# A change to a kernel

A Trainium2 kernel in raw Bass. Each change is traced through the code before it is run; then its result is given, and at the end why.

## The inputs

From the reference program:

~~~python
kernel_name = 'mk_early_fusion_embed_d2_tok_img1024_r4_03e2ab'
~~~

The reference program's inputs, by name, type and shape:

~~~text
x: float32 [16, 256, 256, 1]
x_txt: int32 [16, 32]
L0_tok_Wa: float32 [1024, 1]
L0_tok_ba: float32 [1]
L0_tok_Wd1: float32 [3072, 3]
L0_tok_bd1: float32 [3]
L0_tok_Wd2: float32 [12288, 3]
L0_tok_bd2: float32 [3]
L0_tok_Wd3: float32 [49152, 3]
L0_tok_bd3: float32 [3]
L0_txt_weight: float32 [50257, 256]
L0_txt_lora_A: float32 [50257, 8]
L0_txt_lora_B: float32 [8, 256]
L0_attn_Wq: float32 [256, 1024]
L0_attn_bq: float32 [1024]
L0_attn_Wk: float32 [256, 1024]
L0_attn_bk: float32 [1024]
L0_attn_Wv: float32 [256, 1024]
L0_attn_bv: float32 [1024]
L0_attn_Wo: float32 [1024, 256]
L0_attn_bo: float32 [256]
L0_ffn_g1: float32 [256]
L0_ffn_Wq: float32 [256, 256]
L0_ffn_Wdkv: float32 [256, 128]
L0_ffn_Wuk: float32 [128, 256]
L0_ffn_Wuv: float32 [128, 256]
L0_ffn_Wo: float32 [256, 256]
L0_ffn_g2: float32 [256]
L0_ffn_gate_w: float32 [256, 8]
L0_ffn_w1: float32 [8, 256, 512]
L0_ffn_w2: float32 [8, 512, 256]
L1_attn_U: float32 [256, 32]
L1_ffn_gate_w: float32 [256, 16]
L1_ffn_gate_b: float32 [16]
L1_ffn_ew1: float32 [16, 256, 512]
L1_ffn_ew3: float32 [16, 256, 512]
L1_ffn_ew2: float32 [16, 512, 256]
L1_ffn_sw1: float32 [2, 256, 512]
L1_ffn_sw3: float32 [2, 256, 512]
L1_ffn_sw2: float32 [2, 512, 256]
~~~

## The kernel

This version passes the check below. Parts that the changes do not touch are left out, as marked.

~~~python
from contextlib import ExitStack
import concourse.bass as bass
import numpy as np
from concourse import mybir
ALU = mybir.AluOpType
ACT = mybir.ActivationFunctionType
AX = mybir.AxisListType
F32 = mybir.dt.float32
F32R = mybir.dt.float32r
BF16 = mybir.dt.bfloat16
I32 = mybir.dt.int32
B, IMG, TXT, D = 16, 256, 32, 256
S = IMG + TXT
TR = 96
NJ = S // TR
NT = B * NJ
NTOK = B * S
KD = D // 128
LN_EPS, RMS_EPS = 1e-5, 1e-6
BANK = 512
NEG = -1e30
class Tally:
    def __init__(self, sem, per, ahead=0):
        self.sem, self.per, self.ahead = sem, per, ahead
    def now(self, b, n):
        assert isinstance(b, int) or self.ahead + n > 0
        return b * self.per + (self.ahead + n)
    def before(self, b, n):
        assert self.ahead + n > self.per
        return b * self.per + (self.ahead + n - self.per)
# ... lines 31 to 36 left out
        self.eng, self.sem, self.n = eng, sem, 0
# ... lines 38 to 42 left out
    def __init__(self, eng, sem, per, ahead=0):
# ... lines 44 to 53 left out
def slot(b, j=None):
    return bass.ds(b * NJ, NJ) if j is None else bass.ds(b * NJ + j, 1)
# ... lines 56 to 59 left out
def split_high(act, to, src):
    return act.activation(to, src, ACT.Copy)
# ... lines 62 to 69 left out
def stage_front(nc, A, keep, sem, sb, pb):
    ident = keep["ident"]
    h0 = keep["h0"]
    NI = B // 4
# ... lines 74 to 112 left out
    h0_img = h0.rearrange("(b s) d -> b s d", b=B)
    with nc.Block() as block:
# ... lines 115 to 146 left out
        def _(pool):
# ... lines 148 to 159 left out
            for q in range(4):
                rows = bass.IndirectOffsetOnAxis(ap=tok_id[:, q:q + 1], axis=0)
                pool.indirect_dma_start(lora[:, q], None, A["L0_txt_lora_A"], rows).then_inc(lora_in, 16)
                pool.indirect_dma_start(text[:, q], None, A["L0_txt_weight"], rows).then_inc(text_in, 16)
# ... lines 164 to 181 left out
        def _(dve):
            ch = Chain(dve, fdve)
            def analyse(src, rows, cols, lv, t):
                n = rows * cols // 2
                lo = low[:, 0:n].rearrange("p (r c) -> p r c", r=rows)
                hi = high[:, 0:n].rearrange("p (r c) -> p r c", r=rows)
                dve.tensor_tensor(lo, src[:, :, 0::2], src[:, :, 1::2], ALU.add)
                ch.link(dve.tensor_tensor(hi, src[:, :, 0::2], src[:, :, 1::2], ALU.subtract))
                to = [a.rearrange("p (r c) -> p r c", r=rows // 2)
# ... lines 191 to 218 left out
            ch.link(dve.tensor_tensor(z[:, :, :], p_sum[:, 0:NI * 10].rearrange("p (t n) -> p t n", n=10),
                                      bias[:, :].unsqueeze(1).to_broadcast([128, NI, 10]), ALU.add))
            bands = z[:, :, 0:9].rearrange("p t (l k) -> p t l k", k=3)
            ch.link(dve.tensor_reduce(zm[:, :, :], bands, AX.X, ALU.max))
            for t in range(NI):
                last = dve.tensor_tensor(z[:, t, 0:9].rearrange("p (l k) -> p l k", k=3),
                                         z[:, t, 0:9].rearrange("p (l k) -> p l k", k=3),
                                         zm[:, t].unsqueeze(2).to_broadcast([128, 3, 3]), ALU.subtract)
# ... lines 227 to 240 left out
            def synthesise(src, lv, t, dst, cols):
                n = 512 >> 2 * lv
                rows = n // cols
                v3 = lambda a: a.rearrange("p (r c) -> p r c", r=rows)
# ... lines 245 to 271 left out
class Heads:
    def __init__(self, nc, sem, sb, pb, name, n_heads, lead, pack, causal, split, use, ring):
        self.nh, self.lead, self.pack, self.causal, self.split, self.use, self.ring = n_heads, lead, pack, causal, split, use, ring
        self.gw = 128 // pack
        self.prob = sb(name + "_prob", [TR, 2, NJ, S], F32)
        self.prob_t = sb(name + "_prob_t", [TR, 2, 2 if split else 1, NJ, S], F32R if split else F32)
# ... lines 278 to 281 left out
        self.p_t = [self.p_t_all[:, kt] for kt in range(NJ)]
# ... lines 283 to 286 left out
        self.exp_done = Tally(sem(name + "_exp_done"), NJ * n)
# ... lines 288 to 293 left out
        self.weighted = Tally(sem(name + "_weighted"), n)
# ... lines 295 to 310 left out
    def pe_turn(self, pe, b, hd, ident):
        wait(pe, self.copied, b, self.na * hd)
        wait(pe, self.copied2, b, hd)
        for j in range(NJ):
            wait(pe, self.scaled, b, NJ * hd + j + 1)
            for kt in range(j + 1 if self.causal else NJ):
                mm = pe.transpose(self.p_t[kt][:, TR * j:TR * j + TR],
                                  self.prob[:, hd % 2, j, TR * kt:TR * kt + TR], ident[0:TR, 0:TR])
        mm.then_inc(self.turned.sem, 1)
    def pe_values(self, pe, b, hd, v):
        if hd % self.pack == 0:
            wait(pe, self.heads_out, b, hd // self.pack)
        at = self.gw * (hd % self.pack)
        for kt in range(NJ):
            n0 = TR * kt if self.causal else 0
            p = tuple(self.prob_t[:, hd % 2, part, kt, n0:S] for part in range(2 if self.split else 1))
            if kt == 0 and not self.split:
                wait(pe, self.copied, b, 2 * hd + 2)
            if kt == (0 if self.split else 2):
                wait(pe, self.copied2, b, hd + 1)
            if self.split:
                mm = matmul3(pe, self.p_o[:, n0:S], v(hd, kt), p, kt == 0 and hd % self.pack == 0,
                             kt == NJ - 1 and hd % self.pack == self.pack - 1)
            else:
                mm = pe.matmul(self.p_o[at:at + self.gw, n0:S], v(hd, kt), p[0], start=kt == 0, stop=kt == NJ - 1)
        mm.then_inc(self.weighted.sem, 1)
# ... lines 337 to 347 left out
    def act_exps(self, act, b, hd):
        wait(act, self.turned, b, hd - 1)
        for j in range(NJ):
# ... lines 351 to 353 left out
            act.activation(self.prob[:, hd % 2, j, 0:n], self.ring[u % len(self.ring)][0:TR, 0:n], ACT.Exp,
                           bias=self.neg_max[:, hd % 2, j:j + 1], accum_out=self.row_sum[:, hd % 2, j:j + 1])\
               .then_inc(self.exp_done.sem, 1)
    def act_scale(self, act, b, hd):
        wait(act, self.inv_done, b, hd + 1)
        for j in range(NJ):
            wait(act, self.exp_done, b, NJ * hd + j + 1)
            p = self.prob[:, hd % 2, j, 0:self.keys(j)]
            act.activation(p, p, ACT.Copy, scale=self.inv_sum[:, hd % 2, j:j + 1]).then_inc(self.scaled.sem, 1)
    def copies(self, eng, b, hd):
        wait(eng, self.turned, b, hd + 1)
        wait(eng, self.weighted, b, hd - 1)
    def act_copies(self, act, b, hd):
        self.copies(act, b, hd)
        if self.split:
            split_high(act, self.prob_t[:, hd % 2, 0], self.p_t_all[:, :, 0:S]).then_inc(self.copied.sem, 1)
            return
        for kt in range(self.na):
            n0 = TR * kt if self.causal else 0
            act.activation(self.prob_t[:, hd % 2, 0, kt, n0:S], self.p_t[kt][:, n0:S], ACT.Copy).then_inc(self.copied.sem, 1)
# ... lines 374 to 390 left out
    def dve_inverse(self, dve, b, hd):
        wait(dve, self.exp_done, b, NJ * hd + NJ)
# ... lines 393 to 400 left out
    def dve_copy(self, dve, b, hd):
        self.copies(dve, b, hd)
        if self.split:
            wait(dve, self.copied, b, hd + 1)
            split_low(dve, self.prob_t[:, hd % 2, 1], self.p_t_all[:, :, 0:S], self.prob_t[:, hd % 2, 0]).then_inc(self.copied2.sem, 1)
            return
        n0 = 2 * TR if self.causal else 0
        dve.tensor_copy(self.prob_t[:, hd % 2, 0, 2, n0:S], self.p_t[2][:, n0:S]).then_inc(self.copied2.sem, 1)
    def dve_out(self, dve, b, hd, out):
        if hd % self.pack == self.pack - 1:
            to, bias = out(hd // self.pack)
            wait(dve, self.weighted, b, hd + 1)
# ... lines 413 to 484 left out
def at_first(tally, n):
    return n
def at_turn(b):
    return lambda tally, n: tally.now(b, n)
def stage_attention(nc, A, keep, sem, sb, pb):
# ... lines 490 to 492 left out
    KE = E // 128
# ... lines 494 to 502 left out
    xn = sb("xn", [TR, NJ, D], F32)
# ... lines 504 to 530 left out
    h_done = Tally(sem("h_done"), 2 * KE, 2 * KE)
    empties = {"q": lambda m: (q_low, m + 1), "k": lambda m: (k_low, m + 1), "v": lambda m: (v_low, m + 1),
               "s": lambda hd, j: (heads.exp_done, NJ * hd + j + 1), "o": lambda m, i: (h_done, 2 * m + i + 1),
# ... lines 534 to 541 left out
    turned_x = Tally(sem("turned_x"), KD, KD)
    xn_done = Tally(sem("xn_done"), NJ, NJ)
# ... lines 544 to 553 left out
    with nc.Block() as block:
# ... lines 555 to 577 left out
        def _(pool):
# ... lines 579 to 584 left out
            norm.pool_inverse(pool, eps, minus_half, at_first)
            with pool.Fori(0, B) as b:
                norm.pool_inverse(pool, eps, minus_half, at_turn(b))
        @block.scalar
        def _(act):
            for i, (name, w, k, scale) in enumerate(raws):
                act.wait_ge(raw_in[i % 2], 16 * (i // 2 + 1))
                act.activation(w[:, 0, k], raw[:, i % 2], ACT.Copy, scale=scale).then_inc(raw_high, 1)
            act.wait_ge(w_in, 16 * 5)
            act.activation(bq[:, :], bq[:, :], ACT.Copy, scale=HD ** -0.5).then_inc(bq_done, 1)
            act.wait_ge(bq_done, 1)
            act.wait_ge(q_zeroed, 1)
            def x_parts(at):
                for k in range(KD):
                    act.wait_ge(turned_x.sem, at(turned_x, k + 1))
# ... lines 600 to 611 left out
            def v_parts(m):
                def parts(act, b):
                    wait(act, v_full, b, m + 1)
                    wait(act, heads.weighted, b, 2 * m - 2)
# ... lines 616 to 619 left out
            x_parts(at_first)
# ... lines 621 to 625 left out
            extra[X_AT] = join(extra[X_AT], lambda act, b: x_parts(at_turn(b)))
            with act.Fori(0, B) as b:
                heads.act_steps(act, b, extra)
        @block.tensor
        def _(pe):
            parts = lambda t, *at: tuple(t[(slice(None), p, *at)] for p in range(2))
            def turn_x(at, claim):
                pe.wait_ge(xn_done.sem, at(xn_done, NJ))
                for k in range(KD):
                    if claim:
                        claim(at_use("x", k))
                    for j in range(NJ):
                        mm = pe.transpose(ring.bank(at_use("x", k))[:, TR * j:TR * j + TR], xn[:, j, 128 * k:128 * k + 128],
                                          ident[0:TR, 0:TR])
                    mm.then_inc(turned_x.sem, 1)
# ... lines 641 to 663 left out
            turn_x(at_first, None)
# ... lines 665 to 675 left out
            def values(b):
                def parts(hd, kt):
                    if hd % 2 == 0 and kt == 0:
                        wait(pe, v_low, b, hd // 2 + 1)
                    return tuple(v[:, hd // 2 % 2, p, kt, hd % 2:hd % 2 + 2] for p in range(2))
# ... lines 681 to 703 left out
            wait(pe, heads.exp_done, -1, NJ * (NH + LEAD + 1))
            for t in (q_low, k_low, v_low):
                wait(pe, t, -1, KE + LEAD // 2 + 1)
            extra[X_AT] = join(extra[X_AT], lambda pe, b: turn_x(at_turn(b), lambda u: ring.claim(pe, b, u)))
            with pe.Fori(0, B) as b:
# ... lines 709 to 712 left out
        def _(dve):
            dve.wait_ge(h_in[0], 16)
            dve.sem_inc(h_done.sem, h_done.ahead)
            def prepare(tile, at):
                norm.dve_stats(dve, tile, at)
                norm.dve_apply(dve, tile, lambda j: xn[:, j:j + 1], at, xn_done)
# ... lines 719 to 735 left out
            prepare(lambda j: h[:, j:j + 1], at_first)
# ... lines 737 to 747 left out
            x_parts(at_first)
# ... lines 749 to 759 left out
            def add(m):
                def parts(dve, b):
                    wait(dve, h_done, b, 2 * m)
                    for i, tiles in enumerate(halves):
# ... lines 764 to 767 left out
                        dve.tensor_tensor(to, part, to, ALU.add).then_inc(h_done.sem, 1)
                return parts
            next_tile = lambda b: lambda j: h[:, slot(b + 1, j)]
# ... lines 771 to 776 left out
            extra[X_AT] = join(extra[X_AT], lambda dve, b: x_parts(at_turn(b)))
            late = {hd: add(m) for hd, m in out_at.items()}
            late[6] = lambda dve, b: norm.dve_stats(dve, next_tile(b), at_turn(b))
            late[8] = lambda dve, b: norm.dve_apply(dve, next_tile(b), lambda j: xn[:, j:j + 1], at_turn(b), xn_done)
            with dve.Fori(0, B) as b:
                heads.dve_steps(dve, b, out, extra, late)
def stage_latent(nc, A, keep, sem, sb, pb):
    h, rows, ident, logits = keep["h"], keep["rows"], keep["ident"], keep["logits0"]
    NH, HD, HP = 16, 16, 32
    KE = NH * HP // 128
    NE = 8
# ... lines 788 to 795 left out
    gate = sb("gate0", [128, KD, NE], F32)
# ... lines 797 to 811 left out
    c_t = sb("c_t", [128, S], F32)
# ... lines 813 to 826 left out
        for n, at in (("q", q_at), ("k", k_at), ("v", v_at)):
# ... lines 828 to 840 left out
    logits_done = Tally(sem("logits_done"), 1, 1)
    r_t_done = Tally(sem("r_t_done"), KD, KD)
    empties = {"q": lambda m: (q_done, m + 1), "k": lambda m: (k_done, m + 1), "v": lambda m: (v_done, m + 1),
               "s": lambda hd, j: (heads.exp_done, NJ * hd + j + 1), "o": lambda j: (x1_done, j + 1),
               "t": lambda k: (t_t_done, k + 1), "g": lambda _: (logits_done, 1), "c": lambda _: (c_done, 2),
# ... lines 846 to 856 left out
    xn_done = Tally(sem("lxn_done"), NJ, NJ)
# ... lines 858 to 861 left out
    h_done = Tally(sem("lh_done"), 1)
# ... lines 863 to 868 left out
    with nc.Block() as block:
        @block.sync
        def _(sp):
# ... lines 872 to 875 left out
            sp.dma_start(gate[:, :, :], rows_of(A["L0_ffn_gate_w"])).then_inc(w_in, 16)
# ... lines 877 to 883 left out
        def _(pool):
# ... lines 885 to 896 left out
            prepare(at_first)
            with pool.Fori(0, B) as b:
                prepare(at_turn(b))
# ... lines 900 to 902 left out
                pool.tensor_tensor(h[:, slot(b)], h[:, slot(b)], rows[:, slot(b)], ALU.add).then_inc(h_done.sem, 1)
                pool.wait_ge(h_done.sem, h_done.now(b, 1))
                pool.wait_ge(t_done.sem, t_done.now(b, NJ))
                pool.sem_inc(pool_seen, 1)
                pool.tensor_tensor(rows[:, slot(b)], t_rows[:, :, :], zero[:, :, :], ALU.add).then_inc(rows_done.sem, 1)
        @block.scalar
        def _(act):
# ... lines 910 to 915 left out
            def copies(n, dst, full, done, at, scale=None):
                for k in range(KD):
                    act.wait_ge(full.sem, at(full, k + 1))
                    src = ring.bank(at_use(n, k))[:, 0:S]
                    if scale is None:
                        act.activation(dst[:, k], src, ACT.Copy).then_inc(done.sem, 1)
                    else:
                        act.activation(dst[:, k], src, ACT.Identity, scale=scale[:, k:k + 1]).then_inc(done.sem, 1)
            def q_copies(m):
                def copy(act, b):
                    wait(act, q_full, b, m + 1)
                    for i in range(4):
                        r = slice(HP * i, HP * i + HP)
                        ins = act.activation(q_t[r, 4 * (m % KE) + i], ring.bank(at_use("q", m))[r, 0:S], ACT.Copy, scale=HD ** -0.5)
                    ins.then_inc(q_done.sem, 1)
                return copy
            mean_squares(lambda j: rows[:, j:j + 1], mean_sq, at_first, xn_done, sq_done)
            act.wait_ge(w_in, 16 * 11)
            copies("r", r_t, turned_r, r_t_done, at_first, g1)
# ... lines 935 to 940 left out
            late = {9: lambda act, b: mean_squares(lambda j: rows[:, slot(b + 1, j)], mean_sq, at_turn(b), xn_done, sq_done),
                    R_AT: lambda act, b: copies("r", r_t, turned_r, r_t_done, at_turn(b), g1),
                    O_AT + 1: lambda act, b: mean_squares(lambda j: rows[:, slot(b, j)], mean_sq2, at_turn(b), x1_done, sq2_done),
                    T_AT: lambda act, b: copies("t", t_t, turned_t, t_t_done, at_now(b))}
            with act.Fori(0, B) as b:
                heads.act_steps(act, b, extra, late)
        @block.tensor
        def _(pe):
            def turn(src, src_done, full, n, at, b=-1):
                pe.wait_ge(src_done.sem, at(src_done, NJ))
                for k in range(KD):
                    u = at_use(n, k)
                    if not isinstance(b, int):
                        ring.claim(pe, b, u)
                    for j in range(NJ):
                        mm = pe.transpose(ring.bank(u)[:, TR * j:TR * j + TR], src[:, j, 128 * k:128 * k + 128],
                                          ident[0:TR, 0:TR])
                    mm.then_inc(full.sem, 1)
            def claim(pe, b, u):
                if not isinstance(b, int):
                    ring.claim(pe, b, u)
                elif order[u][0] == "s":
                    wait(pe, heads.exp_done, b, NJ * order[u][1])
# ... lines 964 to 970 left out
            def project_q(m):
                def project(pe, b):
                    u = at_use("q", m)
                    claim(pe, b, u)
                    m4 = 4 * (m % KE)
                    for k in range(KD):
                        mm = pe.matmul(ring.bank(u)[:, 0:S], wq[:, k, m4:m4 + 4], r_t[:, k], start=k == 0, stop=k == KD - 1)
                    mm.then_inc(q_full.sem, 1)
                return project
            def project_k(m):
                def project(pe, b):
                    wait(pe, c_done, b, 2)
                    u = at_use("k", m)
                    claim(pe, b, u)
                    m4 = 4 * (m % KE)
                    pe.matmul(ring.bank(u)[:, 0:S], wuk[:, m4:m4 + 4], c_t[:, :], start=True, stop=True).then_inc(k_full.sem, 1)
                return project
            def project_v(m):
                def project(pe, b):
                    u = at_use("v", m)
                    claim(pe, b, u)
                    m4 = 4 * (m % KE)
                    for j in range(NJ):
                        mm = pe.matmul(ring.bank(u)[0:TR, 128 * j:128 * j + 128], c_t[:, TR * j:TR * j + TR], wuv[:, m4:m4 + 4],
                                       start=True, stop=True)
                    mm.then_inc(v_full.sem, 1)
                return project
# ... lines 998 to 1005 left out
            def router(pe, b):
# ... lines 1007 to 1009 left out
                for j in range(NJ):
                    for k in range(KD):
                        mm = pe.matmul(ring.bank(u)[0:TR, NE * j:NE * j + NE], t_t[:, k, TR * j:TR * j + TR], gate[:, k],
# ... lines 1013 to 1021 left out
            def values(b):
                def part(hd, kt):
                    if hd % 4 == 0 and kt == 0:
                        wait(pe, v_done, b, hd // 4 + 1)
                    return v[:, kt, HP * (hd % NH):HP * (hd % NH) + HP]
# ... lines 1027 to 1029 left out
            turn(xr, xr_done, turned_r, "r", at_first)
# ... lines 1031 to 1035 left out
            for m in range(KE, 2 * KE):
                for project, done in ((project_q, q_done), (project_k, k_done), (project_v, v_done)):
                    project(m)(pe, -1)
# ... lines 1039 to 1041 left out
            wait(pe, heads.exp_done, -1, NJ * (NH + LEAD + 1))
            extra = {}
            for hd in range(LEAD, NH + LEAD):
                extra[hd] = join(*[project(at[hd]) for project, at in ((project_q, q_at), (project_k, k_at), (project_v, v_at)) if hd in at])
            late = {R_AT: lambda pe, b: turn(xr, xr_done, turned_r, "r", at_turn(b), b), C_AT: project_c, O_AT: result,
                    T_AT: lambda pe, b: turn(t_rows, t_done, turned_t, "t", at_now(b), b), G_AT: router}
            with pe.Fori(0, B) as b:
                heads.pe_steps(pe, b, ring.claim, q(b), keys, values(b), ident, masks, extra, late)
        @block.vector
        def _(dve):
            dve.sem_inc(x1_done.sem, x1_done.ahead)
            dve.sem_inc(logits_done.sem, logits_done.ahead)
            def prepare(tile, row, at):
                norm.dve_stats(dve, tile, at)
                norm.dve_apply(dve, tile, row, at, xn_done)
# ... lines 1057 to 1064 left out
            prepare(lambda j: h[:, j:j + 1], lambda j: rows[:, j:j + 1], at_first)
            prepare2(lambda j: rows[:, j:j + 1], at_first)
# ... lines 1067 to 1071 left out
            def c_copy(dve, b):
                wait(dve, c_full, b, 2)
                dve.tensor_copy(c_t[:, :], ring.bank(at_use("c", 0))[:, 0:S]).then_inc(c_done.sem, 1)
# ... lines 1075 to 1086 left out
            def add(dve, b):
                for j in range(NJ):
                    dve.wait_ge(out_full.sem, out_full.now(b, j + 1))
                    to = rows[:, slot(b, j)]
                    dve.tensor_tensor(to, ring.bank(at_use("o", j))[0:TR, 0:D].unsqueeze(1), to, ALU.add).then_inc(x1_done.sem, 1)
            def routed_rows(dve, b):
                dve.wait_ge(rms2.done.sem, rms2.done.now(b, 1))
                for j in range(NJ):
                    dve.scalar_tensor_tensor(out=t_rows[:, j:j + 1], in0=rows[:, slot(b, j)], scalar=rms2.inv[:, j:j + 1],
                                             in1=g2[:, :].unsqueeze(1), op0=ALU.mult, op1=ALU.mult).then_inc(t_done.sem, 1)
            def logits_copy(dve, b):
                dve.wait_ge(gated.sem, gated.now(b, 1))
                dve.tensor_copy(logits[:, slot(b)], ring.bank(at_use("g", 0))[0:TR, 0:NJ * NE].rearrange("p (j e) -> p j e", e=NE))\
                   .then_inc(logits_done.sem, 1)
            next_tile = lambda b: lambda j: h[:, slot(b + 1, j)]
            next_row = lambda b: lambda j: rows[:, slot(b + 1, j)]
# ... lines 1103 to 1113 left out
            late = {7: lambda dve, b: norm.dve_stats(dve, next_tile(b), at_turn(b)),
                    8: lambda dve, b: norm.dve_apply(dve, next_tile(b), next_row(b), at_turn(b), xn_done),
                    10: lambda dve, b: prepare2(next_row(b), at_turn(b)),
                    O_AT: add, T_AT: routed_rows, G_AT: logits_copy}
            with dve.Fori(0, B) as b:
                heads.dve_steps(dve, b, out, extra, late)
class Routing:
    def __init__(self, sem, sb, pb, name, n_experts, slots):
# ... lines 1122 to 1137 left out
        self.slot = slots
# ... lines 1139 to 1153 left out
    def dve_top2(self, dve, ch, scores):
        wide = lambda a: a.unsqueeze(2).to_broadcast([TR, NT, self.ne])
        rank = self.rank[:, :].unsqueeze(1).to_broadcast([TR, NT, self.ne])
        for i, (src, to) in enumerate(((scores, self.first), (self.work[:, :, :], self.second))):
            if i:
                ch.link(dve.scalar_tensor_tensor(out=self.work[:, :, :], in0=self.first[:, :, :], scalar=NEG, in1=scores,
# ... lines 1160 to 1193 left out
class Experts:
    def __init__(self, nc, sem, sb, pb, name, tile_rows, turns, per_set, gated, fixed=False):
# ... lines 1196 to 1208 left out
        self.p_x = [pb(f"{name}_p_x{k}", [128, BANK], F32) for k in range(2)]
# ... lines 1210 to 1271 left out
    def pe_turn(self, pe, b, i, ident):
# ... lines 1273 to 1276 left out
        for k in range(KD):
            for j in range(3):
                mm = pe.transpose(self.p_x[k][:, self.r * j:self.r * (j + 1)], self.x[:, u, j, k::2], ident[0:self.r, 0:self.r])
        mm.then_inc(self.turned.sem, 1)
    def act_x(self, act, b, i):
        act.wait_ge(self.turned.sem, 2 if b is None else self.turned.now(b, i))
        for k in range(KD):
            split_high(act, self.x_t[:, 0, k], self.p_x[k][:, 0:self.n]).then_inc(self.x_high.sem, 1)
    def dve_x(self, dve, b, i):
        for k in range(KD):
            dve.wait_ge(self.x_high.sem, k + 1 if b is None else self.x_high.now(b, 2 * (i - 1) + k + 1))
            split_low(dve, self.x_t[:, 1, k], self.p_x[k][:, 0:self.n], self.x_t[:, 0, k]).then_inc(self.x_low.sem, 1)
# ... lines 1289 to 1312 left out
    def dve_up(self, dve, b, i, c):
        if self.gated:
            dve.wait_ge(self.act_done.sem, self.act_done.now(b, 4 * i + c + 1))
            dve.wait_ge(self.y_full.sem, self.y_full.now(b, 3 * i))
            up, gate = self.p_u[c % 2][:, 0:self.n], self.act[:, c % 2]
            dve.tensor_tensor(self.hid[:, 0, c], up, gate, ALU.mult).then_inc(self.hid_high.sem, 1)
            dve.tensor_tensor(self.prod[:, c % 2], up, gate, ALU.mult).then_inc(self.prod_done.sem, 1)
# ... lines 1320 to 1326 left out
        now = not self.fixed and i % self.per_set == 0
# ... lines 1328 to 1334 left out
        now = not self.fixed and i % self.per_set == 0
# ... lines 1336 to 1361 left out
    def dve_add(self, dve, b, i, h, factor):
        for j in range(3):
# ... lines 1364 to 1366 left out
            dve.scalar_tensor_tensor(out=to, in0=self.p_y[n % 2][0:self.r, 0:D].unsqueeze(1), scalar=factor, in1=to,
# ... lines 1368 to 1375 left out
def pool_scatter(pool, slots, rows, dram, limit, done, done_slots):
    if done_slots:
        pool.wait_ge(done_slots[0], done_slots[1])
    for t in range(NT):
        for i in range(2):
            pool.indirect_dma_start(dram, bass.IndirectOffsetOnAxis(ap=slots[:, i, t:t + 1], axis=0), rows[:, t], None,
# ... lines 1382 to 1406 left out
def stage_experts0(nc, A, keep, sem, sb, pb):
    rows, ident, logits = keep["rows"], keep["ident"], keep["logits0"]
    NE, R = 8, 128
# ... lines 1410 to 1430 left out
    with nc.Block() as block:
        @block.gpsimd
        def _(pool):
# ... lines 1434 to 1440 left out
            pool_scatter(pool, rt.slot, rows, xs, SLOTS0 - 1, scattered, (slots_done, 1))
# ... lines 1442 to 1449 left out
        def _(dve):
# ... lines 1451 to 1454 left out
            rt.dve_top2(dve, ch, logits[:, 0:NT])
# ... lines 1456 to 1459 left out
            ch.link(dve.tensor_tensor(filled[:, :, :], rt.until[:, NT - 1].unsqueeze(2).to_broadcast([128, NE, MOST]),
                                      bound[:, :].unsqueeze(1).to_broadcast([128, NE, MOST]), ALU.is_gt))
# ... lines 1462 to 1465 left out
            ch.link(dve.tensor_tensor(rt.place[:, :, :], rt.place[:, :, :],
                                      start[0:TR].unsqueeze(1).to_broadcast([TR, NT, NE]), ALU.add))
            for i, chosen in enumerate((rt.first, rt.second)):
                rt.dve_take(dve, ch, rt.place[:, :, :], chosen, rt.slot_f[:, i])
            dve.tensor_copy(rt.slot[:, :, :], rt.slot_f[:, :, :]).then_inc(slots_done, 1)
            ch.link(dve.tensor_tensor(passed[:, :, :], chunk_id[:, :].unsqueeze(2).to_broadcast([128, NC + 2, NE]),
                                      chunks_until[:, :].unsqueeze(1).to_broadcast([128, NC + 2, NE]), ALU.is_ge))
# ... lines 1473 to 1479 left out
    with ExitStack() as inner:
# ... lines 1481 to 1486 left out
        with nc.Block() as block:
            @block.sync
            def _(sp):
                ex.sp_ahead(sp)
                ex.x_load(sp, None, 0, xs[0:N].rearrange("(j p) d -> p j d", p=R))
                with sp.Fori(0, ex.turns) as b:
# ... lines 1493 to 1498 left out
            @block.gpsimd
            def _(pool):
                def load(b, s):
                    u = s % 2
                    if b is None:
                        pool.tensor_copy(w_row_now[:, 0:1], w_row[:, 0:1]).then_inc(row_copied.sem, 1)
                        pool.wait_ge(row_copied.sem, 1)
                    else:
                        pool.tensor_copy(w_row_now[:, u:u + 1], w_row[:, bass.ds(b * 2 + s, 1)]).then_inc(row_copied.sem, 1)
                        pool.wait_ge(row_copied.sem, row_copied.now(b, s))
                    for p in ex.pieces:
                        ex.raw_free(pool, b, s, p)
                        if b is not None:
                            pool.sem_inc(rseen, 1)
                        pool.indirect_dma_start(ex.raw[p][:, :], None, weights[p],
                                                bass.IndirectOffsetOnAxis(ap=w_row_now[:, u:u + 1], axis=0))\
                            .then_inc(ex.raw_in[p].sem, 16)
                load(None, 0)
                with pool.Fori(0, ex.turns) as b:
                    for s in range(1, 3):
                        load(b, s)
                for p in ex.pieces:
                    pool.wait_ge(ex.raw_in[p].sem, ex.raw_in[p].now(ex.turns, 0))
            @block.scalar
            def _(act):
                ex.act_ahead(act)
                for p in ex.pieces:
                    ex.w_high_part(act, None, 0, p)
                ex.act_x(act, None, 0)
                with act.Fori(0, ex.turns) as b:
                    for i in range(2):
                        ex.act_chunk(act, b, i)
            @block.tensor
            def _(pe):
                ex.pe_ahead(pe)
                ex.pe_turn(pe, None, 0, ident)
                with pe.Fori(0, ex.turns) as b:
                    for i in range(2):
                        ex.pe_up(pe, b, i)
                        ex.pe_turn(pe, b, i + 1, ident)
                        ex.pe_down(pe, b, i)
            @block.vector
            def _(dve):
                ex.dve_ahead(dve)
                for p in ex.pieces:
                    ex.w_low_part(dve, None, 0, p)
                ex.dve_x(dve, None, 0)
                with dve.Fori(0, ex.turns) as b:
                    for i in range(2):
                        ex.dve_chunk(dve, b, i)
                        ex.dve_out(dve, b, i)
def stage_distance(nc, A, keep, sem, sb, pb):
    h, rows, ident, logits = keep["h"], keep["rows"], keep["ident"], keep["logits1"]
    R, NE = 32, 16
    u3 = sb("u3", [128, KD, 3, R], F32)
    gate = sb("gate1", [128, KD, NE], F32)
    minus_half = sb("minus_half5", [TR, NJ], F32)
    eps = sb("ln_eps5", [TR, NJ], F32)
    zero = sb("zero5", [TR, NJ, D], F32)
    xn = sb("dxn", [TR, NJ, D], F32)
    xc = sb("dxc", [TR, NJ, D], F32)
    x_t = sb("dx_t", [128, KD, S], F32)
    c_t = sb("dc_t", [128, KD, S], F32)
    q_t = sb("dq_t", [3 * R, S], F32)
    k_t = sb("dk_t", [3 * R, S], F32)
    prob = sb("dprob", [TR, NJ, S], F32)
    prob_t = sb("dprob_t", [TR, NJ, S], F32)
    neg_max = sb("dneg_max", [TR, NJ], F32)
    row_sum = sb("drow_sum", [TR, NJ], F32)
    inv_sum = sb("dinv_sum", [TR, NJ], F32)
    p_s = [pb(f"dp_s{j}", [TR, BANK], F32) for j in range(NJ)]
    p_t = [pb(f"dp_t{j}", [TR, BANK], F32) for j in range(NJ)]
    p_x = [pb(f"dp_x{k}", [128, BANK], F32) for k in range(KD)]
    cb = Combine(sem, sb, "cb0", keep["slots0"], keep["weight0"], ahead=1)
    norm = Norm(sem, sb, "ln5", ahead=1)
    norm_c = Norm(sem, sb, "ln6", ahead=0)
    xn_done, xc_done = Tally(sem("dxn_done"), NJ, NJ), Tally(sem("dxc_done"), NJ)
    turned_x, turned_c = Tally(sem("dturned_x"), 1, 1), Tally(sem("dturned_c"), 1, 1)
    kept_x, kept_c = Tally(sem("dkept_x"), 1, 1), Tally(sem("dkept_c"), 1, 1)
    x_t_done, c_t_done = Tally(sem("dx_t_done"), KD, KD), Tally(sem("dc_t_done"), KD, KD)
# ... lines 1579 to 1585 stand in the diff
    with nc.Block() as block:
        @block.sync
        def _(sp):
            for i in range(3):
                sp.dma_start(u3[:, :, i], rows_of(A["L1_attn_U"])).then_inc(w_in, 16)
            sp.dma_start(gate[:, :, :], rows_of(A["L1_ffn_gate_w"])).then_inc(w_in, 16)
        @block.gpsimd
        def _(pool):
            pool.memset(minus_half[:, :], -0.5).then_inc(consts, 1)
            pool.memset(eps[:, :], LN_EPS).then_inc(consts, 1)
            pool.memset(zero[:, :, :], 0.0).then_inc(consts, 1)
            pool.wait_ge(consts, 5)
            pool.sem_inc(kept_c.sem, kept_c.ahead)
            def keep_rows(src, src_done, to, done, at):
                pool.wait_ge(src_done.sem, at(src_done, NJ))
                pool.sem_inc(pool_seen, 1)
                pool.tensor_tensor(to, src[:, :, :], zero[:, :, :], ALU.add).then_inc(done.sem, 1)
            cb.pool_gather(pool, 0, keep["ys"], 0)
            cb.pool_gather(pool, 1, keep["ys"], 1)
            norm.pool_inverse(pool, eps, minus_half, at_first)
            keep_rows(xn, xn_done, rows[:, 0:NJ], kept_x, at_first)
            for b in range(B):
                norm.pool_inverse(pool, eps, minus_half, at_turn(b))
                if b + 1 < B:
                    cb.pool_gather(pool, min(b + 2, B - 1), keep["ys"], b + 2)
                keep_rows(xn, xn_done, rows[:, slot(b + 1)], kept_x, at_turn(b))
                norm_c.pool_inverse(pool, eps, minus_half, at_now(b))
                keep_rows(xc, xc_done, rows[:, slot(b)], kept_c, at_now(b))
        @block.scalar
        def _(act):
            act.sem_inc(c_t_done.sem, c_t_done.ahead)
            act.sem_inc(logits_done.sem, logits_done.ahead)
            def project(at):
                act.wait_ge(turned_x.sem, at(turned_x, 1))
                for k in range(KD):
                    act.activation(x_t[:, k], p_x[k][:, 0:S], ACT.Copy).then_inc(x_t_done.sem, 1)
                act.wait_ge(y_full.sem, at(y_full, 1))
                act.activation(q_t[0:R, :], p_x[0][0:R, 0:S], ACT.Copy, scale=2.0).then_inc(y_done.sem, 1)
                act.activation(k_t[0:R, :], p_x[0][0:R, 0:S], ACT.Copy).then_inc(y_done.sem, 1)
                act.activation(q_t[R:2 * R, :], p_x[0][R:2 * R, 0:S], ACT.Square).then_inc(y_done.sem, 1)
                act.activation(k_t[2 * R:3 * R, :], p_x[0][2 * R:3 * R, 0:S], ACT.Square).then_inc(y_done.sem, 1)
            def exps(at):
                for j in range(NJ):
# ... lines 1629 to 1648 stand in the diff
            pe.sem_inc(turned_c.sem, turned_c.ahead)
            pe.sem_inc(weighted.sem, weighted.ahead)
            def turn(src, src_done, done, at):
                pe.wait_ge(src_done.sem, at(src_done, NJ))
                for k in range(KD):
                    for j in range(NJ):
                        mm = pe.transpose(p_x[k][:, TR * j:TR * j + TR], src[:, j, 128 * k:128 * k + 128], ident[0:TR, 0:TR])
                mm.then_inc(done.sem, 1)
            def project(at):
                pe.wait_ge(x_t_done.sem, at(x_t_done, KD))
                for k in range(KD):
                    mm = pe.matmul(p_x[0][0:3 * R, 0:S], u3[:, k], x_t[:, k], start=k == 0, stop=k == KD - 1)
                mm.then_inc(y_full.sem, 1)
            def scores(at):
                pe.wait_ge(y_done.sem, at(y_done, 4))
                for j in range(NJ):
                    pe.matmul(p_s[j][:, 0:S], q_t[:, TR * j:TR * j + TR], k_t[:, :], start=True, stop=True)\
# ... lines 1666 to 1697 stand in the diff
        def _(dve):
            def maxima(at):
                for j in range(NJ):
                    dve.wait_ge(scored.sem, at(scored, j + 1))
                    dve.tensor_reduce(neg_max[:, j:j + 1], p_s[j][:, 0:S], AX.X, ALU.max, negate=True)\
                       .then_inc(max_done.sem, 1)
            dve.memset(q_t[2 * R:3 * R, :], -1.0).then_inc(consts, 1)
            dve.memset(k_t[R:2 * R, :], -1.0).then_inc(consts, 1)
            cb.dve_add(dve, at_first, lambda j: h[:, j:j + 1], lambda i, j: cb.weight[:, i, j:j + 1])
            norm.dve_stats(dve, lambda j: h[:, j:j + 1], at_first)
            norm.dve_apply(dve, lambda j: h[:, j:j + 1], lambda j: xn[:, j:j + 1], at_first, xn_done)
            maxima(at_first)
            with dve.Fori(0, B) as b:
                cb.dve_add(dve, at_turn(b), lambda j: h[:, slot(b + 1, j)], lambda i, j: cb.weight[:, i, slot(b + 1, j)])
                dve.sem_inc(norm.stats_seen, 1)
                norm.dve_stats(dve, lambda j: h[:, slot(b + 1, j)], at_turn(b))
                dve.wait_ge(turned_x.sem, turned_x.before(b, 1))
                dve.wait_ge(kept_x.sem, kept_x.before(b, 1))
                norm.dve_apply(dve, lambda j: h[:, slot(b + 1, j)], lambda j: xn[:, j:j + 1], at_turn(b), xn_done)
                dve.wait_ge(exp_done.sem, exp_done.before(b, NJ))
                dve.reciprocal(inv_sum[:, :], row_sum[:, :]).then_inc(inv_done.sem, 1)
                dve.wait_ge(inv_done.sem, inv_done.now(b, 1))
                for j in range(NJ):
                    dve.wait_ge(weighted.sem, weighted.now(b, j + 1))
                    to = h[:, slot(b, j)]
                    dve.scalar_tensor_tensor(out=to, in0=p_t[j][:, 0:D].unsqueeze(1), scalar=inv_sum[:, j:j + 1], in1=to,
                                             op0=ALU.mult, op1=ALU.add).then_inc(h_done.sem, 1)
                maxima(at_turn(b))
                dve.wait_ge(h_done.sem, h_done.now(b, NJ))
                dve.sem_inc(norm_c.stats_seen, 1)
                norm_c.dve_stats(dve, lambda j: h[:, slot(b, j)], at_now(b))
                dve.wait_ge(turned_c.sem, turned_c.before(b, 1))
                dve.wait_ge(kept_c.sem, kept_c.before(b, 1))
                norm_c.dve_apply(dve, lambda j: h[:, slot(b, j)], lambda j: xc[:, j:j + 1], at_now(b), xc_done)
CAP = 720
LOWEST = -3.4028234663852886e38
def shared_expert(nc, A, keep, sem, e, pool_work, slots=None, weight=None):
    h, rows, ident = keep["h"], keep["rows"], keep["ident"]
    with ExitStack() as inner:
        sb = lambda name, shape, dt: inner.enter_context(nc.sbuf_tensor(name, shape, dt))
        pb = lambda name, shape, dt: inner.enter_context(nc.psum_tensor(name, shape, dt))
        ex = Experts(nc, sem, sb, pb, f"sh{e}", TR, B // 2, 1, True, fixed=True)
        cb = Combine(sem, sb, "cb1", slots, weight, 0) if slots is not None else None
        out_stored = sem(f"out_stored{e}")
        out = keep["out"].rearrange("b (j p) d -> p (b j) d", p=TR)
        with nc.Block() as block:
            @block.sync
            def _(sp):
                ex.x_load(sp, None, 0, rows[:, 0:NJ])
                for p, (name, k) in enumerate((("sw1", KD), ("sw3", KD), ("sw2", 4))):
                    sp.dma_start(ex.raw[p][:, :], A["L1_ffn_" + name][e].rearrange("(p k) n -> p (k n)", k=k)).then_inc(ex.raw_in[p].sem, 16)
                with sp.Fori(0, ex.turns) as b:
                    for i in range(2):
                        ex.x_load(sp, b, i + 1, rows[:, slot(b * 2 + i + 1)])
                    if cb:
                        for i in range(2):
                            sp.wait_ge(cb.added.sem, b * (4 * NJ) + 2 * NJ * (i + 1))
                            sp.dma_start(out[:, slot(b * 2 + i)], h[:, slot(b * 2 + i)]).then_inc(out_stored, 16)
                if cb:
                    sp.wait_ge(out_stored, 16 * B)
            @block.gpsimd
            def _(pool):
                if cb:
                    for b in range(B):
                        cb.pool_gather(pool, b, keep["ys"][0:SLOTS1], b)
                else:
                    pool_work(pool)
            @block.scalar
            def _(act):
                ex.act_ahead(act)
                for p in ex.pieces:
                    ex.w_high_part(act, None, 0, p)
                ex.act_x(act, None, 0)
                with act.Fori(0, ex.turns) as b:
                    for i in range(2):
                        ex.act_chunk(act, b, i)
            @block.tensor
            def _(pe):
                ex.pe_ahead(pe)
                ex.pe_turn(pe, None, 0, ident)
                with pe.Fori(0, ex.turns) as b:
# ... lines 1779 to 1783 left out
            def _(dve):
# ... lines 1785 to 1788 left out
                with dve.Fori(0, ex.turns) as b:
                    for i in range(2):
                        ex.dve_chunk(dve, b, i)
                        ex.dve_add(dve, b, i, lambda j: h[:, slot(b * 2 + i, j)], 0.5)
                        if cb:
                            dve.wait_ge(ex.y_done.sem, ex.y_done.now(b, 3 * i + 3))
                            at = lambda tally, n: b * (2 * tally.per) + (tally.per * i + n)
                            cb.dve_add(dve, at, lambda j: h[:, slot(b * 2 + i, j)], lambda c, j: weight[:, c, slot(b * 2 + i, j)])
def stage_experts1(nc, A, keep, sem, sb, pb):
    rows, ident, logits = keep["rows"], keep["ident"], keep["logits1"]
    xs, ys = keep["xs"], keep["ys"]
    NE, R = 16, 120
# ... lines 1801 to 1807 left out
    rdve, rseen, b_in, shifted, exp_done, slots_done, scattered = route_sem
    steps = 31
    with ExitStack() as inner:
# ... lines 1811 to 1831 left out
        with nc.Block() as block:
# ... lines 1833 to 1841 left out
            def _(act):
                act.wait_ge(shifted, 1)
                act.activation(score[:, :, :], score[:, :, :], ACT.Exp).then_inc(exp_done, 1)
            @block.tensor
            def _(pe):
# ... lines 1847 to 1851 left out
                with pe.Fori(0, steps) as b:
# ... lines 1853 to 1856 left out
            def _(dve):
                ch = Chain(dve, rdve)
                wide = lambda a: a.unsqueeze(2).to_broadcast(shape)
                each = lambda a: a.unsqueeze(1).to_broadcast(shape)
                lg = logits[:, 0:NT]
# ... lines 1862 to 1864 left out
                dve.wait_ge(exp_done, 1)
# ... lines 1866 to 1886 left out
                with dve.Fori(0, steps) as b:
# ... lines 1888 to 1921 left out
                ch.link(dve.tensor_copy(rt.slot[:, :, :], rt.slot_f[:, :, :]))
                ch.link(dve.tensor_scalar(gather_slot[:, :, :], rt.slot_f[:, :, :], float(SLOTS1 - 1), None, ALU.min))
    shared_expert(nc, A, keep, sem, 0, lambda pool: pool_scatter(pool, slots, rows, xs, SLOTS1 - 1, scattered, None))
    with ExitStack() as inner:
# ... lines 1926 to 1928 left out
        with nc.Block() as block:
            @block.sync
            def _(sp):
                ex.sp_ahead(sp)
                ex.x_load(sp, None, 0, xs[0:N].rearrange("(j p) d -> p j d", p=R))
                with sp.Fori(0, ex.turns) as b:
# ... lines 1935 to 1942 left out
            def _(pool):
                def load(b, s, e):
                    for p, (name, k) in enumerate((("ew1", KD), ("ew3", KD), ("ew2", 4))):
                        ex.raw_free(pool, b, s, p)
                        pool.sem_inc(rseen, 1)
                        pool.dma_start(ex.raw[p][:, :].unsqueeze(1),
                                       A["L1_ffn_" + name][e].rearrange("e (p k) n -> p e (k n)", k=k)).then_inc(ex.raw_in[p].sem, 16)
                load(None, 0, slice(0, 1))
                with pool.Fori(0, ex.turns - 1) as b:
# ... lines 1952 to 1958 left out
            def _(act):
# ... lines 1960 to 1963 left out
                with act.Fori(0, ex.turns) as b:
# ... lines 1965 to 1967 left out
            def _(pe):
                ex.pe_ahead(pe)
                ex.pe_turn(pe, None, 0, ident)
                with pe.Fori(0, ex.turns) as b:
# ... lines 1972 to 1976 left out
            def _(dve):
# ... lines 1978 to 1981 left out
                with dve.Fori(0, ex.turns) as b:
# ... lines 1983 to 1987 left out
def build(nc, A, out, debug=None):
    with ExitStack() as whole:
        def sem(name):
            return whole.enter_context(nc.semaphore(name))
        def big(name):
            return whole.enter_context(nc.sbuf_tensor(name, [TR, NT + NJ, D], F32))
        keep = {
            "ident": whole.enter_context(nc.sbuf_tensor("ident", [128, 128], F32)),
            "logits0": whole.enter_context(nc.sbuf_tensor("logits0", [TR, NT + NJ, 8], F32)),
            "logits1": whole.enter_context(nc.sbuf_tensor("logits1", [TR, NT + NJ, 16], F32)),
# ... lines 1998 to 2005 left out
        for n, stage in enumerate(STAGES):
# ... lines 2007 to 2009 left out
            if stage is stage_latent and "rows" not in keep:
                keep["rows"] = big("rows")
            with ExitStack() as here:
# ... lines 2013 to 2017 left out
                pb = lambda name, shape, dt: here.enter_context(nc.psum_tensor(name, shape, dt))
# ... lines 2019 to 2038 left out
def kernel(**inputs):
# ... lines 2040 to 2047 left out
    out = nc.dram_tensor("out_h", (B, S, D), F32, kind="ExternalOutput").ap()
    build(nc, A, out)
    return run_bass_kernel_spmd(nc, [arrays], core_ids=[0]).results[0]["out_h"]
~~~

## The check

Each version is built for the chip and then run in the instruction-level simulator with its race detector on. The run must end, and the outputs must be finite and agree with the reference within bounds. A version can fail by a data race, a semaphore race, a deadlock, NaN or inf, wrong values, a read of memory that it has not written, or a refusal by the build. The simulator fills memory that was never written with NaN and refuses most reads of bytes that still belong to an earlier tile.

## Change 1, to the kernel above

~~~diff
--- before.py
+++ after.py
@@ -1579,7 +1579,7 @@
     y_full, y_done = Tally(sem("dy_full"), 1, 1), Tally(sem("dy_done"), 4, 4)
     scored, max_done, exp_done = (Tally(sem("d" + n), NJ, NJ) for n in ("scored", "max_done", "exp_done"))
     inv_done, h_done = Tally(sem("dinv_done"), 1), Tally(sem("dh_done"), NJ)
-    turned_p, p_t_done = Tally(sem("dturned_p"), 1), Tally(sem("dp_t_done"), NJ)
+    turned_p, p_t_done = Tally(sem("dturned_p"), 1, 1), Tally(sem("dp_t_done"), NJ, NJ)
     weighted = Tally(sem("dweighted"), NJ, NJ)
     gated, logits_done = Tally(sem("dgated"), 1), Tally(sem("dlogits_done"), 1, 1)
     w_in, consts, pool_seen = sem("dist_w_in"), sem("dist_consts"), sem("dpool_seen")
@@ -1629,20 +1629,23 @@
                     act.wait_ge(max_done.sem, at(max_done, j + 1))
                     act.activation(prob[:, j], p_s[j][:, 0:S], ACT.Exp, bias=neg_max[:, j:j + 1],
                                    accum_out=row_sum[:, j:j + 1]).then_inc(exp_done.sem, 1)
+            def keep_turned(at):
+                act.wait_ge(turned_p.sem, at(turned_p, 1))
+                for j in range(NJ):
+                    act.activation(prob_t[:, j], p_t[j][:, 0:S], ACT.Copy).then_inc(p_t_done.sem, 1)
             project(at_first)
             exps(at_first)
+            keep_turned(at_first)
             with act.Fori(0, B) as b:
-                act.wait_ge(turned_p.sem, turned_p.now(b, 1))
-                for j in range(NJ):
-                    act.activation(prob_t[:, j], p_t[j][:, 0:S], ACT.Copy).then_inc(p_t_done.sem, 1)
                 project(at_turn(b))
                 act.wait_ge(inv_done.sem, inv_done.now(b, 1))
                 exps(at_turn(b))
+                keep_turned(at_turn(b))
                 act.wait_ge(turned_c.sem, turned_c.now(b, 1))
                 for k in range(KD):
                     act.activation(c_t[:, k], p_x[k][:, 0:S], ACT.Copy).then_inc(c_t_done.sem, 1)
                 act.wait_ge(gated.sem, gated.now(b, 1))
-                act.activation(logits[:, slot(b)], p_t[0][:, 0:NJ * NE].rearrange("p (j e) -> p j e", e=NE), ACT.Copy)\
+                act.activation(logits[:, slot(b)], p_x[1][0:TR, S:S + NJ * NE].rearrange("p (j e) -> p j e", e=NE), ACT.Copy)\
                    .then_inc(logits_done.sem, 1)
         @block.tensor
         def _(pe):
@@ -1666,32 +1669,39 @@
                       .then_inc(scored.sem, 1)
             pe.wait_ge(consts, 5)
             pe.wait_ge(w_in, 16 * 4)
-            turn(xn, xn_done, turned_x, at_first)
-            project(at_first)
-            scores(at_first)
-            with pe.Fori(0, B) as b:
-                pe.wait_ge(exp_done.sem, exp_done.before(b, NJ))
-                pe.wait_ge(logits_done.sem, logits_done.before(b, 1))
+            def turn_probs(at):
+                pe.wait_ge(exp_done.sem, at(exp_done, NJ))
                 for j in range(NJ):
                     for kt in range(NJ):
                         mm = pe.transpose(p_t[kt][:, TR * j:TR * j + TR], prob[:, j, TR * kt:TR * kt + TR], ident[0:TR, 0:TR])
                 mm.then_inc(turned_p.sem, 1)
+            def weigh(b, j):
+                for kt in range(NJ):
+                    mm = pe.matmul(p_t[j][:, 0:D].unsqueeze(1), prob_t[:, kt, TR * j:TR * j + TR], rows[:, slot(b, kt)],
+                                   start=kt == 0, stop=kt == NJ - 1)
+                mm.then_inc(weighted.sem, 1)
+            turn(xn, xn_done, turned_x, at_first)
+            project(at_first)
+            scores(at_first)
+            turn_probs(at_first)
+            with pe.Fori(0, B) as b:
+                pe.wait_ge(kept_x.sem, kept_x.before(b, 1))
+                pe.wait_ge(p_t_done.sem, p_t_done.before(b, NJ))
+                weigh(b, 0)
                 pe.wait_ge(c_t_done.sem, c_t_done.before(b, KD))
+                pe.wait_ge(logits_done.sem, logits_done.before(b, 1))
                 turn(xn, xn_done, turned_x, at_turn(b))
-                pe.wait_ge(kept_x.sem, kept_x.before(b, 1))
-                pe.wait_ge(p_t_done.sem, p_t_done.now(b, NJ))
-                for j in range(NJ):
-                    for kt in range(NJ):
-                        mm = pe.matmul(p_t[j][:, 0:D].unsqueeze(1), prob_t[:, kt, TR * j:TR * j + TR], rows[:, slot(b, kt)],
-                                       start=kt == 0, stop=kt == NJ - 1)
-                    mm.then_inc(weighted.sem, 1)
+                weigh(b, 1)
                 project(at_turn(b))
                 scores(at_turn(b))
+                weigh(b, 2)
+                pe.wait_ge(h_done.sem, h_done.now(b, NJ))
+                turn_probs(at_turn(b))
                 turn(xc, xc_done, turned_c, at_now(b))
                 pe.wait_ge(c_t_done.sem, c_t_done.now(b, KD))
                 for j in range(NJ):
                     for k in range(KD):
-                        mm = pe.matmul(p_t[0][:, NE * j:NE * j + NE], c_t[:, k, TR * j:TR * j + TR], gate[:, k],
+                        mm = pe.matmul(p_x[1][0:TR, S + NE * j:S + NE * j + NE], c_t[:, k, TR * j:TR * j + TR], gate[:, k],
                                        start=k == 0, stop=k == KD - 1)
                 mm.then_inc(gated.sem, 1)
         @block.vector
~~~

### Trace

**Step 1. The hunks.**
- Tallies: `turned_p` goes from (1, 0) to (1, 1) and `p_t_done` from (3, 0) to (3, 3).
- ACT: the `prob_t` copies become `keep_turned(at)`, called once before the loop and once per trip after `exps`. The router logits are read from `p_x[1][0:TR, S:S + NJ * NE]` instead of `p_t[0]`.
- PE: the probability transposes become `turn_probs(at)`, called once ahead and then late in each trip. The value matmuls become `weigh(b, j)`, spread around `turn`, `project` and `scores`. The `logits_done.before` wait moves from the loop top to directly ahead of `turn(xn)`, and a wait on `h_done.now(b, NJ)` is new. The router matmuls write `p_x[1]` from column 288.

**Step 2. Do the shifted counts agree?**
`now(b, n)` is `b*per + ahead + n`; `before` subtracts `per`.
- `turned_p`: the prologue makes it 1, and trip b makes it b+2. ACT waits for 1 in `keep_turned(at_first)` and for b+2 in trip b. Trip 0: 2. Trip 7: 9. Trip 15: 17.
- `p_t_done`: ACT makes it 3 in the prologue and 3b+6 by the end of trip b's copies. PE waits `before(b, NJ)` = 3b+3, which is 3, 24 and 48 for b = 0, 7, 15. That is the set copied before trip b. The assertion in `before` needs 3+3 > 3, which holds.
- `exp_done` has ahead 3. `turn_probs(at_first)` waits 3 and trip b waits 3b+6, the exps of the same trip.
- `h_done` has ahead 0, and only the DVE adds increment it. PE waits 3b+3, all three adds of trip b.
- `logits_done` starts at 1 from `act.sem_inc`, and `before(b, 1)` = b+1. Trip 0 passes at once; trip 1 needs the first logits copy.

Every count matches its producer, and each of these semaphores has one incrementing engine once its initial amount is in.

**Step 3. Can the trip now close a cycle?**
Prologue: PE reaches `turn_probs(at_first)` after `scores(at_first)`. ACT's `exps(at_first)` need `maxima(at_first)`, which need only `scored`. PE then raises `turned_p` to 1 and ACT copies.

Trip 0: PE needs `kept_x` 1, which Pool gives in its prologue, and `p_t_done` 3. `weigh(0, 0)` takes `weighted` from its initial 3 to 4. `turn(xn)` needs `xn_done` 6; DVE applies that before it waits on any `weighted` of this trip. `weigh(0, 1)` gives 5. `project` and `scores` need ACT's `project(at_turn(b))`, which comes first in ACT's trip. `weigh(0, 2)` gives 6.

PE then waits for `h_done` 3. Could DVE be stuck before its third add? Its waits are `exp_done.before` (3), its own `inv_done`, and `weighted.now(0, j + 1)` = 4, 5, 6, all issued already. After the adds DVE runs `maxima(at_turn(b))`, and PE has already issued `scores`. ACT passes `inv_done` 1 and those maxima, and `exp_done` reaches 6. `turn_probs` proceeds, `turned_p` is 2, and ACT copies. DVE meanwhile makes `xc`, PE turns it, ACT makes `c_t`, the router runs, and ACT copies the logits.

Trip 7 has the same shape: `weighted` runs 24 to 27, `h_done` is 24. Trip 15 turns the extra set 16, whose exps were already computed before the change; nothing consumes its copies. No wait points forward round a circle.

**Step 4. Are the `p_t` banks claimed safely?**
Their users in order are: transposes, ACT copies, `weigh`, DVE adds, transposes again. `weigh(b, 0)` comes after `p_t_done` 3b+3, so ACT has finished all three banks, which also covers `weigh(b, 1)` and `weigh(b, 2)` later on the same queue. DVE reads `p_t[0]` after its own `weighted` count, while PE at most writes `p_t[1]`, `p_t[2]`, `p_x` or `p_s`; the pool gives a 2 KiB bank to each. The next transposes write all three `p_t`, and `pe.wait_ge(h_done.sem, h_done.now(b, NJ))` holds them until the last add has completed. The Trainium skill's page "PSUM — Partial Sum Buffer" makes any PE write beside a VectorE read in one bank and quadrant a collision, so that line carries the ordering.

**Step 5. Are `prob` and `prob_t` overwritten early?**
`exps(at_turn(b))` overwrite `prob` set b. Its transposes are complete, because ACT waited on `turned_p` b+1 in the preceding `keep_turned`. The removed in-trip wait is therefore replaced by an earlier one on the same engine.

`keep_turned(at_turn(b))` overwrites `prob_t`, which `weigh(b, 2)` reads as late as after `scores`. ACT waits `turned_p` b+2, set by a transpose issued after `h_done`, itself after `weighted` for all three groups. The reads have ended.

The loop-top `exp_done.before` wait also guarded `p_s` against `scores`. Set b's exps were awaited in the previous `turn_probs`, before this trip's `scores`. `row_sum` still sits behind `inv_done.now(b, 1)`.

**Step 6. The new router place in `p_x[1]`.**
Columns run from 288 to 336, below 512, so one bank holds them; partitions are 0 to 95 of 128. Does a `start` spoil live data there? It clears only bits, and the transposed `xc` in columns 0 to 287 has been copied already: PE waits `c_t_done.now(b, KD)` first. The three j groups run one after another with k inside, so no open group loses its bits.

ACT's read of `p_x[1]` waits `gated.now(b, 1)`, set on the final matmul; the PSUM page says matmuls complete in program order. The next PE write to `p_x[1]` is `turn(xn)` in trip b+1, after `pe.wait_ge(logits_done.sem, logits_done.before(b, 1))`. In between, PE writes only `p_t[0]` through `weigh(b+1, 0)`. The bytes are written each trip before their read, and ACT may read fp32 PSUM; the shapes [96, 3, 16] agree.

Was the earlier `x_t` reader done before `turn(xc)`? `project` waited for `x_t_done` and `scores` for `y_done`, which covers both `p_x` banks.

**Step 7. `rows`.**
`weigh(b, 0)` now precedes `turn(xn)`, and its `kept_x.before(b, 1)` wait moved with it. Pool later overwrites `rows[:, slot(b)]` from `xc`, but `xc_done` follows `h_done`, which follows `weighted` of all three groups. Pool's other write goes to slot b+1, disjoint from what `weigh(b, ·)` reads; in trip b+1 `kept_x` is awaited again.

**Step 8. Weighing.**
The arithmetic is unchanged: `weigh` uses the same operands per group, and DVE's `inv_sum` is still set b when the adds use it. The unprinted bodies of `norm` and `cb` are untouched. The riskiest new access is the late transpose write to `p_t` against DVE's reads, closed by the `h_done.now(b, NJ)` wait; second is the shared `p_x[1]` bank, closed by the moved `logits_done.before` wait. The forecast is that the version passes.

Verdict before the run: it passes the check (chance of passing: 93 in 100).

### Result

The version passed the check.

## Why change 1 passed

A near version failed with a data race:

~~~text
PsumBankConflict: PSUM bank conflict (core 0): PE WRITE(dp_x1) and the earlier Activation READ(dp_x1) both use PSUM bank 7, partitions 0-31, and nothing orders them: the earlier instruction is Activation instruction #4819 and engine PE is only synchronized with Activation instructions through #4818.
Prior Instruction I-7208 : ACT Activation out=[dt.float32@logits1_set:R[Activation_tmp_7206][[816, 96], [1, 48]]] in=[dt.float32@dp_x1_set+288:[[512, 96], [1, 48]], 0, 1, 0] func=ActivationFunctionType.Copy  update:S[dlogits_done]++1
[cut]
~~~

From that version to this one:

~~~diff
--- before.py
+++ after.py
@@ -1690,4 +1690,5 @@
                 weigh(b, 0)
                 pe.wait_ge(c_t_done.sem, c_t_done.before(b, KD))
+                pe.wait_ge(logits_done.sem, logits_done.before(b, 1))
                 turn(xn, xn_done, turned_x, at_turn(b))
                 weigh(b, 1)
@@ -1699,5 +1700,4 @@
                 turn(xc, xc_done, turned_c, at_now(b))
                 pe.wait_ge(c_t_done.sem, c_t_done.now(b, KD))
-                pe.wait_ge(logits_done.sem, logits_done.before(b, 1))
                 for j in range(NJ):
                     for k in range(KD):
~~~

The easiest place to break is the new home of the router logits. They now share `p_x[1]`, bank 7 in the message, with the `turn` transposes. ACT reads columns 288 to 335 after `gated`, and the next PE write to that bank is `turn(xn, xn_done, turned_x, at_turn(b))` of the following trip.

The line that orders them is `pe.wait_ge(logits_done.sem, logits_done.before(b, 1))` ahead of that call. Its value b+1 needs the logits copies of all trips before b. The `c_t_done.before` wait beside it covers only the `c_t` copies, which ACT issues before the logits copy.

The near version had the `logits_done` wait after `turn(xc, ...)`. Its message fits: the prior access reads `dp_x1_set+288` and updates `dlogits_done`. PE is synchronized only through #4818, likely the last `c_t` copy, one instruction short of #4819. The PE instruction is not printed; it is likely the first transpose into `p_x[1]` in `turn(xn)`.

The rule, that an engine pair on one bank and quadrant must be ordered whatever the columns, comes from the message and from the Trainium skill's page "PSUM — Partial Sum Buffer". By that page the near version would risk a collision on a chip; not run.

The other reuse, late transposes into `p_t`, is held by `h_done.now(b, NJ)`.

The trace in hindsight. The forecast was right. Step 6 decided it: it found the next PE write to `p_x[1]` and the `logits_done.before` wait in front of it, exactly the line the near version had too late. Step 8 ranked `p_t` against DVE first and this bank second; both reuses are closed by the lines named. The counts recompute: `turned_p` 2, 9, 17; `p_t_done` 3, 24, 48; `weighted` 4, 5, 6 in trip 0; `h_done` 24 in trip 7. The pass settles, for the simulator, the deadlock question of step 3 and the overwrite questions of steps 4, 5 and 7. Steps 3, 7 and 8 lean on `norm` and `cb`, whose bodies are left out.

To carry over. When a result is moved into unused columns of a PSUM bank that another producer refills, check that the reader of the new columns is awaited before the first refill of that bank. A wait on an earlier copy by the same reading engine does not cover it.
